# A change to a kernel

A Trainium2 kernel in raw Bass. Each change is traced through the code before it is run; then its result is given, and at the end why.

## The inputs

The reference program's inputs, by name, type and shape:

~~~text
L0_attn_x: float32 [8, 512, 128]
L0_attn_Wqkv: float32 [384, 128]
L0_attn_Wo: float32 [128, 128]
L0_attn_log_xi: float32 [16]
L0_attn_pi_gate_logit: float32 [16]
L0_attn_e_gate_logit: float32 [16]
L0_ffn_wqkv: float32 [2, 128, 1536]
L0_ffn_q_scale: float32 [2, 64]
L0_ffn_k_scale: float32 [2, 64]
L0_ffn_wo: float32 [2, 512, 128]
L0_ffn_ln_g: float32 [2, 128]
L0_ffn_ln_b: float32 [2, 128]
L0_ffn_w1: float32 [2, 128, 682]
L0_ffn_b1: float32 [2, 682]
L0_ffn_w2: float32 [2, 341, 128]
L0_ffn_b2: float32 [2, 128]
~~~

## The kernel

This version passes the check below. Parts that the changes do not touch are left out, as marked.

~~~python
from contextlib import ExitStack
import concourse.bass as bass
from concourse import mybir
F32 = mybir.dt.float32
BF16 = mybir.dt.bfloat16
I32 = mybir.dt.int32
ALU = mybir.AluOpType
ACT = mybir.ActivationFunctionType
AX = mybir.AxisListType
P = 128
SEQS, TOK, DM = 8, 512, 128
NT = TOK // P
AH, AD = 16, 8
PAIRS = AH // 2
LAYERS, FH, FD = 2, 8, 64
CH = FH // 2
WIN = 64
HID = int(DM * 4 * 2 / 3)
HCH = [(j * P, min(P, HID - j * P)) for j in range((HID + P - 1) // P)]
LNS = 2 + LAYERS
Q_PARTS, K_PARTS = (0, 0, 1, 1, 0, 2), (0, 1, 0, 1, 2, 0)
DECAY_ROW = len(Q_PARTS) * AD
MAX_ROW = DECAY_ROW + 6
K_SCORE, K_SHIFTED = MAX_ROW, MAX_ROW + 3
RSQRT_MAGIC = 0x5F3759DF
NEWTON = 3
RSQRT_STEPS = 2 + 3 * NEWTON
SECTION = {0: (0, 512), 1: (512, 384), 3: (896, 128), 2: (1024, 256)}
PT_COLS = 1280
PASS = [((0,), 0, 512), ((1, 3), 512, 512), ((2,), 1024, 256)]
GROUP = 4
GROUPS = AH // GROUP
ST_UNITS = len(PASS) * GROUP
A_SPREAD = 7
A_PROJ = 9
A_S = 22
S_UNITS = AH * NT
A_MAXT = A_S + S_UNITS // 2 + 1
A_ST = A_MAXT + 5
A_TAIL = A_ST + GROUPS * ST_UNITS
A_TICKS = A_TAIL + 17
F_RSQRT, F_QKT, F_ATT = 11, 13, 18
F_WO = F_ATT + 13
F_LN = F_WO + 2
F_MLP = F_LN + 7
F_LAYER = F_MLP + 7
F_TICKS = LAYERS * F_LAYER + 3
def merged():
    a = [0.3] * A_TICKS
    for k in range(S_UNITS // 2):
        a[A_S + k] = 0.7
    for k in range(GROUPS * ST_UNITS):
        a[A_ST + k] = 0.8
    f = [0.5] * F_TICKS
    for l in range(LAYERS):
        for k in range(1, 13):
            f[F_LAYER * l + k] = 1.5
        for k in range(13):
            f[F_LAYER * l + F_ATT + k] = 3.5
        for k in (F_WO, F_MLP, F_MLP + 1, F_MLP + 5):
            f[F_LAYER * l + k] = 3.0
    at = []
    for who, cost in (("A", a), ("F", f)):
        done, total = 0.0, sum(cost)
        for k, c in enumerate(cost):
            at.append((done / total, who, k))
            done += c
    return [(who, k) for _, who, k in sorted(at)]
def build(nc, x, consts, a_w, a_vec, f_w, f_vec, out):
    (ident_d, causal_d, band_d, posfreq_d, pos_d, sign_d, rope_d) = consts
    (awqk_d, awv_d, awo_d) = a_w
    (pi_gate_d, log_xi_d, e_gate_d) = a_vec
    (wqkv_d, wo_d, w1_d, w2_d) = f_w
    (qkscale_d, ln_gb_d, b1_d, b2_d) = f_vec
    with ExitStack() as ctx:
        def sb(name, shape, dt=F32):
            return ctx.enter_context(nc.sbuf_tensor(name, shape, dt))
        ident = sb("ident", [P, P])
        ident_b = sb("ident_b", [P, P], BF16)
        causal = sb("causal", [P, 2, P], BF16)
        band = sb("band", [P, 2, P], BF16)
        mean_w = sb("mean_w", [P, P])
        awqk = sb("awqk", [P, 4, P])
        awv = sb("awv", [P, P])
# ... lines 85 to 87 left out
        w1 = sb("w1", [P, LAYERS, 2 * HID])
        w2 = sb("w2", [P, LAYERS, len(HCH), P])
        ln_gb = sb("ln_gb", [P, LAYERS, 2])
        b1 = sb("b1", [P, LAYERS, 2, len(HCH)])
        b2 = sb("b2", [P, LAYERS])
        a_rot = sb("a_rot", [P, 4, TOK])
# ... lines 94 to 96 left out
        sign = sb("sign", [P, 1])
        dec = sb("dec", [AH, 8])
        x_in = sb("x_in", [P, NT, DM])
        xT = sb("xT", [P, TOK])
# ... lines 101 to 105 left out
        part = sb("part", [P, 2, 3, TOK], BF16)
        qP = sb("qP", [P, PAIRS, TOK], BF16)
        kP = sb("kP", [P, PAIRS, TOK], BF16)
        negm = sb("negm", [P, NT, 2, PAIRS])
        negm_r = sb("negm_r", [P, NT, 2, PAIRS])
# ... lines 111 to 138 left out
        qT = sb("qT", [P, CH, TOK])
        kT = sb("kT", [P, CH, WIN + TOK])
        v_own = sb("v_own", [P, NT, FH, FD + 1])
        v_cross = sb("v_cross", [P, NT, FH, FD + 1])
        nm = sb("nm", [P, 2, CH])
        rlf = sb("rlf", [P, 2, CH])
# ... lines 145 to 147 left out
        ps = ctx.enter_context(nc.psum_tensor("ps", [P, 8, 512], F32))
        F_BANKS = 5
        def fbank(n):
            return ps[:, 3 + n % F_BANKS, :]
        per_round = {}
        def sem(name, per):
            s = ctx.enter_context(nc.semaphore(name))
            per_round[id(s)] = per
            return s
        def after(s, rnd, n):
            return rnd * per_round[id(s)] + n
# ... lines 159 to 164 left out
        xT_ps = sem("xT_ps", 1)
        xT_sb = sem("xT_sb", 1)
        a_ln_mean = sem("a_ln_mean", 2)
        a_ln_cent = sem("a_ln_cent", 2)
        a_ln_sq = sem("a_ln_sq", 2)
        a_ln_var = sem("a_ln_var", 2)
        a_ln_rsqrt = sem("a_ln_rsqrt", 2 * RSQRT_STEPS)
        a_ln_spread = sem("a_ln_spread", 2)
        a_ln_out = sem("a_ln_out", 2)
        a_proj = sem("a_proj", 5)
        a_prod = sem("a_prod", 4)
        a_rot_sum = sem("a_rot_sum", 2)
        a_hi = sem("a_hi", 2)
        a_rest = sem("a_rest", 2)
        a_mid = sem("a_mid", 2)
        a_lo = sem("a_lo", 2)
        a_packed = sem("a_packed", 16 * 4 * len(Q_PARTS))
        a_v = sem("a_v", 1)
        a_s = sem("a_s", S_UNITS)
        a_max = sem("a_max", S_UNITS)
        a_maxparts = sem("a_maxparts", 4)
        a_maxT = sem("a_maxT", 1)
        a_maxT_sb = sem("a_maxT_sb", 1)
        a_max_in = sem("a_max_in", 32)
        a_st = sem("a_st", GROUPS * ST_UNITS)
        a_exp = sem("a_exp", GROUPS * ST_UNITS)
        a_pv = sem("a_pv", GROUPS)
        a_o_sb = sem("a_o_sb", GROUPS)
        a_oT = sem("a_oT", GROUPS)
        a_rl = sem("a_rl", GROUPS)
        a_norm = sem("a_norm", GROUPS)
        a_oN_T = sem("a_oN_T", 1)
        a_oA = sem("a_oA", 1)
        a_y = sem("a_y", 1)
        a_x1 = sem("a_x1", 1)
        res_kept = sem("res_kept", 1)
        f_shift = sem("f_shift", 4)
        f_proj = sem("f_proj", 3 * NT)
# ... lines 203 to 212 left out
        f_v = sem("f_v", NT)
        f_v_cross = sem("f_v_cross", 32)
        f_s = sem("f_s", 2 * NT)
        f_max = sem("f_max", 2 * NT)
# ... lines 217 to 269 left out
        def ring_bank(what):
            return ps[:, ring_at[what] % 2, :]
        MERGED = merged()
        ALONE_A = [("A", k) for k in range(A_TICKS)]
        ALONE_F = [("F", k) for k in range(F_TICKS)]
        N_CONST = 16 * (16 + 6 * LAYERS)
        block = ctx.enter_context(nc.Block())
        @block.sync
        def _(sp):
# ... lines 279 to 296 left out
            for side, (dst, row0) in enumerate(((qP, DECAY_ROW), (kP, DECAY_ROW + 3))):
                for par in range(2):
                    for p3 in range(3):
                        row = 64 * par + row0 + p3
                        sp.dma_start(dst[row:row + 1, :, :],
                                     part[PAIRS * par:PAIRS * par + PAIRS, side, p3, :]).then_inc(decay_in, 16)
            sp.wait_ge(decay_in, 16 * 12)
            def pack(i):
                for side, (dst, order) in enumerate(((qP, Q_PARTS), (kP, K_PARTS))):
                    sp.wait_ge(a_lo, after(a_lo, i, side + 1))
                    sp.wait_ge(a_mid, after(a_mid, i, side + 1))
                    sp.wait_ge(a_hi, after(a_hi, i, side + 1))
                    for par in range(2):
                        for seg, p3 in enumerate(order):
                            row = 64 * par + AD * seg
                            sp.dma_start(dst[row:row + AD, :, :],
                                         part[64 * par:64 * par + 64, side, p3, :]).then_inc(a_packed, 16)
            def pack_max(i):
                sp.wait_ge(a_maxT_sb, after(a_maxT_sb, i, 1))
                for par in range(2):
                    row = 64 * par + MAX_ROW
                    sp.dma_start(qP[row:row + 3, :, :], mT[3 * PAIRS * par:3 * PAIRS * (par + 1), :]).then_inc(a_max_in, 16)
            with sp.Fori(0, SEQS - 1) as i:
                pack(i)
# ... lines 321 to 356 left out
        def _(act):
# ... lines 358 to 367 left out
            def attention(k, i):
                if k == 1:
                    act.wait_ge(xT_ps, after(xT_ps, i, 1))
                    act.copy(xT[:], ps[:, 0, :]).then_inc(xT_sb, 1)
                if k == 4:
                    act.wait_ge(a_ln_cent, after(a_ln_cent, i, 1))
# ... lines 374 to 377 left out
                if k == A_PROJ + 3:
                    act.wait_ge(a_proj, after(a_proj, i, 5))
                    act.copy(vA[:, :, :, 0:AD], ps[:, 2, :].rearrange("p (t h d) -> p t h d", t=NT, h=AH)).then_inc(a_v, 1)
                if k == A_PROJ + 4:
                    act.wait_ge(a_rest, after(a_rest, i, 1))
# ... lines 383 to 388 left out
                if k == A_MAXT + 1:
                    act.wait_ge(a_maxT, after(a_maxT, i, 1))
                    act.copy(mT[:], ps[0:6 * PAIRS, 0, :]).then_inc(a_maxT_sb, 1)
                m = k - A_ST
                if 1 <= m <= GROUPS * ST_UNITS:
# ... lines 394 to 401 left out
                if n == 2 and 1 <= g <= GROUPS:
                    act.wait_ge(a_pv, after(a_pv, i, g))
                    if g >= 2:
                        act.wait_ge(a_oT, after(a_oT, i, g - 1))
                    act.copy(oP[:], ps[:, 2, :]).then_inc(a_o_sb, 1)
                if k == A_TAIL + 7:
                    act.wait_ge(a_oN_T, after(a_oN_T, i, 1))
                    act.copy(oA[:], ps[:, 2, :]).then_inc(a_oA, 1)
                if k == A_TAIL + 12:
                    act.wait_ge(a_ln_cent, after(a_ln_cent, i, 2))
                    act.activation(sq[:], xf[:], ACT.Square).then_inc(a_ln_sq, 1)
            def layers(k, i):
                l, k = divmod(k, F_LAYER)
                lay = i * LAYERS + l
                if l == LAYERS:
# ... lines 417 to 424 left out
                    u = k - 2
                    act.wait_ge(f_proj, after(f_proj, lay, u + 1))
                    if u >= 2:
                        act.wait_ge(f_ss, after(f_ss, lay, u - 1))
                    act.activation(sqf[:, u % 2, :], fbank(u), ACT.Square).then_inc(f_sq, 1)
                if 2 + 2 * NT <= k < 2 + 3 * NT:
                    u = k - 2
                    t = u - 2 * NT
                    act.wait_ge(f_proj, after(f_proj, lay, u + 1))
                    act.copy(v_own[:, t, :, 0:FD], fbank(u).rearrange("p (h d) -> p h d", h=FH)).then_inc(f_v, 1)
                if F_QKT < k <= F_QKT + NT:
                    for u in (2 * (k - F_QKT) - 2, 2 * (k - F_QKT) - 1):
                        act.wait_ge(f_qkT, after(f_qkT, lay, u + 1))
                        t = u % NT
                        dst = qT[:, :, P * t:P * t + P] if u < NT else kT[:, :, WIN + P * t:WIN + P * t + P]
                        act.copy(dst, fbank(3 * NT + u).rearrange("p (c q) -> p c q", c=CH)).then_inc(f_qkT_sb, 1)
                if k == F_QKT + 2:
                    act.wait_ge(f_v, after(f_v, lay, NT))
                    act.dma_start(v_cross[0:WIN, :, :, :], v_own[0:WIN, :, :, :]).then_inc(f_v_cross, 16)
                    act.dma_start(v_cross[WIN:P, 1:NT, :, :], v_own[WIN:P, 0:NT - 1, :, :]).then_inc(f_v_cross, 16)
                v = k - F_ATT
                if 1 <= v <= 2 * NT:
                    w = v - 1
                    act.wait_ge(f_shifted, after(f_shifted, lay, w + 1))
                    act.activation(ex[:, w % 2], ex[:, w % 2], ACT.Exp).then_inc(f_exp, 1)
                if 2 <= v < 2 + 2 * NT:
                    w = v - 2
                    act.wait_ge(f_pT, after(f_pT, lay, w + 1))
                    if w >= 2:
                        act.wait_ge(f_o, after(f_o, lay, w - 1))
                    act.copy(pTf[:, w % 2], fbank(2).rearrange("p (c q) -> p c q", c=CH)).then_inc(f_pT_sb, 1)
                if 6 <= v < 6 + 2 * NT and v % 2 == 0:
                    t = (v - 6) // 2
                    act.wait_ge(f_oT, after(f_oT, lay, t + 1))
                    act.copy(oT[:, :, P * t:P * t + P], fbank(4).rearrange("p (c q) -> p c q", c=CH)).then_inc(f_oT_sb, 1)
                if k == F_LN + 2:
                    act.wait_ge(f_ln_cent, after(f_ln_cent, lay, 1))
                    act.activation(sqf[:, 0, :], nT[:], ACT.Square).then_inc(f_ln_sq, 1)
                if k == F_MLP + 2:
                    for j, (_, w) in enumerate(HCH):
                        act.wait_ge(f_w1, after(f_w1, lay, j + 1))
                        act.activation(gel[0:w, j, :], fbank(3 + j)[0:w], ACT.Gelu, bias=b1[0:w, l, 1, j:j + 1]).then_inc(f_gelu, 1)
            for who, k in ALONE_A:
                attention(k, 0)
            with act.Fori(0, SEQS - 1) as i:
                for who, k in MERGED:
                    if who == "A":
                        attention(k, i + 1)
                    else:
                        layers(k, i)
            for who, k in ALONE_F:
                layers(k, SEQS - 1)
            act.wait_ge(y_out, 16 * (SEQS + 1))
        @block.vector
        def _(dve):
            pd = pre_dve
            cnt = [0]
            def link(ins):
                cnt[0] += 1
                ins.then_inc(pd, 1)
                dve.wait_ge(pd, cnt[0])
# ... lines 486 to 503 left out
            TWO_PI = 6.283185307179586
# ... lines 505 to 540 left out
            def a_products(i, units):
                for u in units:
                    dve.wait_ge(a_proj, after(a_proj, i, u + 1))
                    dve.tensor_tensor(prod[:, u, :], ps[:, (u + 1) % 3, :], a_rot[:, u, :], ALU.mult).then_inc(a_prod, 1)
            def a_rotated(i, side):
                dve.wait_ge(a_prod, after(a_prod, i, 2 * side + 2))
                dve.tensor_tensor(rot[:, side, :], prod[:, 2 * side, :], prod[:, 2 * side + 1, :], ALU.add).then_inc(a_rot_sum, 1)
            def a_remainder(i, side):
                dve.wait_ge(a_hi, after(a_hi, i, side + 1))
                dve.tensor_tensor(rot[:, side, :], rot[:, side, :], part[:, side, 0, :], ALU.subtract).then_inc(a_rest, 1)
            def a_lowest(i, side):
                dve.wait_ge(a_mid, after(a_mid, i, side + 1))
                dve.tensor_tensor(part[:, side, 2, :], rot[:, side, :], part[:, side, 1, :], ALU.subtract).then_inc(a_lo, 1)
            def attention(k, i, first):
                for n, (t0, src, dst) in enumerate(((0, xT, xn), (A_TAIL + 8, x1T, xf))):
                    if k == t0 + 3:
                        dve.wait_ge(a_ln_mean, after(a_ln_mean, i, n + 1))
                        if n and not first:
                            dve.wait_ge(f_mid, after(f_mid, (i - 1) * LAYERS, 1))
                        dve.tensor_tensor(dst[:], src[:], ps[:, 1, :], ALU.subtract).then_inc(a_ln_cent, 1)
                    if k == t0 + 6:
                        dve.wait_ge(a_ln_var, after(a_ln_var, i, n + 1))
                        dve.tensor_scalar(rstd[:, 0, :], ps[:, 1, 0:NT], 1e-5, None, ALU.add).then_inc(a_ln_rsqrt, 1)
                        rsqrt(dve, rstd[:, 1, :], rstd[:, 0, :], rstd[:, 2, :], a_ln_rsqrt, i, n * RSQRT_STEPS)
                    if k == t0 + 8:
                        dve.wait_ge(a_ln_spread, after(a_ln_spread, i, n + 1))
                        dve.wait_ge(a_ln_sq, after(a_ln_sq, i, n + 1))
                        dve.tensor_tensor(dst[:], dst[:], ps[:, 0, :], ALU.mult).then_inc(a_ln_out, 1)
                if k == A_PROJ + 1:
                    a_products(i, (0, 1))
                    a_rotated(i, 0)
                    a_products(i, (2,))
                if k == A_PROJ + 3:
                    a_remainder(i, 0)
                    a_products(i, (3,))
                    a_rotated(i, 1)
                if k == A_PROJ + 5:
                    a_lowest(i, 0)
                    a_remainder(i, 1)
                if k == A_PROJ + 7:
                    a_lowest(i, 1)
                if A_S <= k < A_S + S_UNITS // 2:
                    for u in (2 * (k - A_S), 2 * (k - A_S) + 1):
                        h, t = divmod(u, NT)
                        dve.wait_ge(a_s, after(a_s, i, u + 1))
                        dve.tensor_reduce(negm[:, t, h % 2, h // 2:h // 2 + 1], ps[:, u % 3, 0:P * (t + 1)], AX.X,
                                          ALU.max, negate=True).then_inc(a_max, 1)
                if k == A_MAXT - 1:
                    dve.wait_ge(a_max, after(a_max, i, S_UNITS))
                    dve.tensor_copy(negm_p[:, :, :, 0, :], negm[:]).then_inc(a_maxparts, 1)
                    dve.wait_ge(a_maxparts, after(a_maxparts, i, 1))
                    dve.tensor_tensor(negm_r[:], negm[:], negm_p[:, :, :, 0, :], ALU.subtract).then_inc(a_maxparts, 1)
                    dve.wait_ge(a_maxparts, after(a_maxparts, i, 2))
                    dve.tensor_copy(negm_p[:, :, :, 1, :], negm_r[:]).then_inc(a_maxparts, 1)
                    dve.wait_ge(a_maxparts, after(a_maxparts, i, 3))
                    dve.tensor_tensor(negm_p[:, :, :, 2, :], negm_r[:], negm_p[:, :, :, 1, :], ALU.subtract).then_inc(a_maxparts, 1)
                g, n = divmod(k - A_ST, ST_UNITS)
                if n == 5 and 1 <= g <= GROUPS:
                    g -= 1
                    dve.wait_ge(a_oT, after(a_oT, i, g + 1))
                    acc = ring_bank(("oT", g)).rearrange("p (t h d) -> p t h d", t=NT, h=GROUP)
                    dve.reciprocal(rl[:, g % 2], acc[:, :, :, AD]).then_inc(a_rl, 1)
                    dve.wait_ge(a_rl, after(a_rl, i, g + 1))
                    dve.tensor_tensor(oN[:, :, GROUP * g:GROUP * (g + 1), :], acc[:, :, :, 0:AD],
                                      rl[:, g % 2].unsqueeze(3).broadcast_to([P, NT, GROUP, AD]), ALU.mult).then_inc(a_norm, 1)
                if k == A_TAIL + 9:
                    dve.wait_ge(a_y, after(a_y, i, 1))
                    if not first:
                        dve.wait_ge(res_kept, after(res_kept, i - 1, 1))
                    dve.tensor_tensor(x1T[:], xT[:], ps[:, 0, :], ALU.add).then_inc(a_x1, 1)
            def shift(src):
                dve.tensor_copy(hT[0:64, :], src[0:64, :]).then_inc(f_shift, 1)
                dve.tensor_copy(hT[64:P, 1:TOK], src[64:P, 0:TOK - 1]).then_inc(f_shift, 1)
            def layers(k, i):
                l, k = divmod(k, F_LAYER)
                lay = i * LAYERS + l
                if l == LAYERS:
# ... lines 618 to 621 left out
                    return
                src = xf if l == 0 else cur
                if k == 0:
                    if l == 0:
                        dve.wait_ge(a_ln_out, after(a_ln_out, i, 2))
                    else:
                        dve.wait_ge(f_next, after(f_next, lay - 1, 1))
                    shift(src)
# ... lines 630 to 633 left out
                if 3 <= k < 3 + 2 * NT:
# ... lines 635 to 637 left out
                    dve.tensor_reduce(ss[:, 0, u, :], sqf[:, u % 2, :].rearrange("p (h d) -> p h d", h=FH),
                                      AX.X, ALU.add).then_inc(f_ss, 1)
                    if u >= 2:
                        dve.wait_ge(f_rope, after(f_rope, lay, u - 1))
# ... lines 642 to 650 left out
                if k == F_RSQRT:
                    dve.wait_ge(f_ss, after(f_ss, lay, 2 * NT))
                    flat = [ss[:, n].rearrange("p u h -> p (u h)") for n in range(3)]
                    dve.tensor_scalar(flat[0], flat[0], 1e-24, None, ALU.max).then_inc(f_rsqrt, 1)
                    rsqrt(dve, flat[1], flat[0], flat[2], f_rsqrt, lay, 0)
                if F_RSQRT < k <= F_RSQRT + NT:
# ... lines 657 to 676 left out
                if 0 <= v < 2 * NT:
                    dve.wait_ge(f_s, after(f_s, lay, v + 1))
                    sc = fbank(v % 2).rearrange("p (c k) -> p c k", c=CH)
                    dve.tensor_reduce(nm[:, v % 2], sc, AX.X, ALU.max, negate=True).then_inc(f_max, 1)
                    dve.wait_ge(f_max, after(f_max, lay, v + 1))
                    if v >= 2:
# ... lines 683 to 702 left out
                for j, (_, w) in enumerate(HCH):
                    if k == F_MLP + (3, 3, 4)[j]:
                        dve.wait_ge(f_w1, after(f_w1, lay, len(HCH) + j + 1))
                        dve.wait_ge(f_gelu, after(f_gelu, lay, j + 1))
                        dve.scalar_tensor_tensor(hid[0:w, j, :], fbank(3 + len(HCH) + j)[0:w], b1[0:w, l, 0, j:j + 1],
# ... lines 708 to 722 left out
        def _(pe):
            def transpose4(bank, src):
                for t in range(4):
                    last = pe.transpose(bank[:, P * t:P * t + P], src(t), ident[:])
                return last
            def variance(bank, squares):
                for t in range(NT):
                    last = pe.matmul(bank[:, t:t + 1], squares[:, P * t:P * t + P], mean_w[:, 0:1], start=True, stop=True)
                return last
            def spread(bank, y):
                for t in range(NT):
                    last = pe.matmul(bank[:, P * t:P * t + P], y[:, 1, t:t + 1].broadcast_to([P, P]), ident[:],
                                     start=True, stop=True)
                return last
# ... lines 737 to 739 left out
            def a_ring_free(i, what):
                n = ring_at[what]
                if n >= 2:
                    kind, m = ring[n - 2]
                    if kind == "st":
                        pe.wait_ge(a_exp, after(a_exp, i, m + 1))
                    else:
                        pe.wait_ge(a_norm, after(a_norm, i, m + 1))
            def a_values(i, g, j):
                col, w = SECTION[j]
                unit = [n for n, (tiles, _, _) in enumerate(PASS) if j in tiles][0]
                pe.wait_ge(a_exp, after(a_exp, i, ST_UNITS * g + GROUP * (unit + 1)))
                if j == 0 and g:
                    pe.wait_ge(a_o_sb, after(a_o_sb, i, g))
                for hh in range(GROUP):
                    last = pe.matmul(ps[32 * hh:32 * hh + 32, 2, P * j:TOK], vA[:, j, GROUP * g + hh, :],
                                     pT[:, hh, col:col + w], start=(j == 0), stop=(j == 2))
                if j == 2:
                    last.then_inc(a_pv, 1)
            def attention(k, i, first):
                if k == 0:
                    pe.wait_ge(x_loaded, after(x_loaded, i, 16))
                    if not first:
                        pe.wait_ge(a_ln_out, after(a_ln_out, i - 1, 2))
                    transpose4(ps[:, 0, :], lambda t: x_in[:, t, :]).then_inc(xT_ps, 1)
                for n, (t0, src) in enumerate(((0, xT), (A_TAIL + 8, x1T))):
                    if k == t0 + 2:
                        if n:
                            pe.wait_ge(a_x1, after(a_x1, i, 1))
                        else:
                            pe.wait_ge(xT_sb, after(xT_sb, i, 1))
                        pe.matmul(ps[:, 1, :], mean_w[:], src[:], start=True, stop=True).then_inc(a_ln_mean, 1)
                    if k == t0 + 5:
                        pe.wait_ge(a_ln_sq, after(a_ln_sq, i, n + 1))
                        variance(ps[:, 1, :], sq).then_inc(a_ln_var, 1)
                    if k == t0 + A_SPREAD:
                        pe.wait_ge(a_ln_rsqrt, after(a_ln_rsqrt, i, (n + 1) * RSQRT_STEPS))
                        spread(ps[:, 0, :], rstd).then_inc(a_ln_spread, 1)
                if k == A_PROJ:
                    pe.wait_ge(a_ln_out, after(a_ln_out, i, 1))
                    for u in range(3):
                        pe.matmul(ps[:, (u + 1) % 3, :], awqk[:, u, :], xn[:], start=True, stop=True).then_inc(a_proj, 1)
                if k == A_PROJ + 2:
                    pe.wait_ge(a_prod, after(a_prod, i, 2))
                    pe.matmul(ps[:, 1, :], awqk[:, 3, :], xn[:], start=True, stop=True).then_inc(a_proj, 1)
                    for t in range(NT):
                        last = pe.matmul(ps[:, 2, P * t:P * t + P], xn[:, P * t:P * t + P], awv[:], start=True, stop=True)
                    last.then_inc(a_proj, 1)
                if A_S <= k < A_S + S_UNITS // 2:
                    if k == A_S:
                        pe.wait_ge(a_packed, after(a_packed, i, 16 * 4 * len(Q_PARTS)))
                        pe.wait_ge(a_v, after(a_v, i, 1))
                    for u in (2 * (k - A_S), 2 * (k - A_S) + 1):
                        h, t = divmod(u, NT)
                        if u >= 3:
                            pe.wait_ge(a_max, after(a_max, i, u - 2))
                        rows = slice(64 * (h % 2), 64 * (h % 2) + K_SCORE)
                        pe.matmul(ps[:, u % 3, 0:P * (t + 1)], qP[rows, h // 2, P * t:P * t + P],
                                  kP[rows, h // 2, 0:P * (t + 1)], start=True, stop=False)
                        pe.matmul(ps[:, u % 3, P * t:P * t + P], ident_b[:], causal[:, 0, :],
                                  start=False, stop=True).then_inc(a_s, 1)
                if k == A_MAXT:
                    pe.wait_ge(a_maxparts, after(a_maxparts, i, 4))
                    for t in range(NT):
                        last = pe.matmul(ps[0:6 * PAIRS, 0, P * t:P * t + P], negm_p[:, t].rearrange("p a m h -> p (a m h)"),
                                         ident_b[:], start=True, stop=True)
                    last.then_inc(a_maxT, 1)
                m = k - A_ST
                g, n = divmod(m, ST_UNITS)
                if 0 <= m < GROUPS * ST_UNITS:
                    if m == 0:
                        pe.wait_ge(a_max_in, after(a_max_in, i, 32))
                    a_ring_free(i, ("st", m))
                    h = GROUP * g + n % GROUP
                    rows = slice(64 * (h % 2), 64 * (h % 2) + K_SHIFTED)
                    off = 0
                    for c, j in enumerate(PASS[n // GROUP][0]):
                        w = SECTION[j][1]
                        bank = ring_bank(("st", m))
                        pe.matmul(bank[:, off:off + w], kP[rows, h // 2, P * j:P * j + P], qP[rows, h // 2, P * j:TOK],
                                  start=(c == 0), stop=False, skip_group_check=True)
                        last = pe.matmul(bank[:, off:off + P], ident_b[:], causal[:, 1, :], start=False, stop=True,
                                         skip_group_check=True)
                        off += w
                    last.then_inc(a_st, 1)
                if n == 1 and 1 <= g <= GROUPS:
                    a_values(i, g - 1, 2)
# ... lines 827 to 832 left out
                if k == A_TAIL + 6:
                    pe.wait_ge(a_norm, after(a_norm, i, GROUPS))
                    transpose4(ps[:, 2, :], lambda t: oN[:, t].rearrange("p h d -> p (h d)")).then_inc(a_oN_T, 1)
                if k == A_TAIL + 8:
                    pe.wait_ge(a_oA, after(a_oA, i, 1))
                    pe.matmul(ps[:, 0, :], awo[:], oA[:], start=True, stop=True).then_inc(a_y, 1)
            def layers(k, i):
                l, k = divmod(k, F_LAYER)
                lay = i * LAYERS + l
                if l == LAYERS:
# ... lines 843 to 846 left out
                if 1 <= k < 1 + 3 * NT:
# ... lines 848 to 855 left out
                    pe.matmul(fbank(u), hT[:, P * t:P * t + P], wqkv[:, l, CH * P * kind:CH * P * (kind + 1)],
                              start=True, stop=True).then_inc(f_proj, 1)
                if F_QKT <= k < F_QKT + NT:
                    for u in (2 * (k - F_QKT), 2 * (k - F_QKT) + 1):
# ... lines 860 to 877 left out
                if 3 <= v < 3 + 2 * NT:
                    w = v - 3
                    t, par = divmod(w, 2)
                    pe.wait_ge(f_pT_sb, after(f_pT_sb, lay, w + 1))
                    if w == 0:
                        pe.wait_ge(f_v_cross, after(f_v_cross, lay, 32))
                    else:
                        pe.wait_ge(f_norm, after(f_norm, lay, w))
                    for c in range(CH):
                        h = 2 * c + par
                        cols = slice((FD + 1) * c, (FD + 1) * (c + 1))
                        pe.matmul(fbank(3)[0:64, cols], pTf[:, w % 2, c, 0:64], v_cross[:, t, h, :],
                                  start=True, stop=True, skip_group_check=True)
                        last = pe.matmul(fbank(3)[64:P, cols], pTf[:, w % 2, c, 64:P], v_own[:, t, h, :],
                                         start=True, stop=True, skip_group_check=True)
                    last.then_inc(f_o, 1)
                if 5 <= v < 5 + 2 * NT and v % 2:
                    t = (v - 5) // 2
                    pe.wait_ge(f_norm, after(f_norm, lay, 2 * t + 2))
                    if t:
                        pe.wait_ge(f_oT_sb, after(f_oT_sb, lay, t))
                    transpose4(fbank(4), lambda c: oS[:, t % 2, 2 * c:2 * c + 2, :].rearrange("p h d -> p (h d)")).then_inc(f_oT, 1)
                if 0 <= v < 2 * NT:
                    t, par = divmod(v, 2)
                    if v == 0:
                        pe.wait_ge(f_qkT_sb, after(f_qkT_sb, lay, 2 * NT))
                    if v >= 2:
                        pe.wait_ge(f_shifted, after(f_shifted, lay, v - 1))
                    bank = fbank(v % 2)
                    rows = slice(64 * par, 64 * par + 64)
                    pe.matmul(bank.rearrange("p (c k) -> p c k", c=CH), ident_b[:],
                              band[:, 0 if t else 1, :].unsqueeze(1).broadcast_to([P, CH, P]),
                              start=True, stop=False, skip_group_check=True)
                    for c in range(CH):
                        q0 = P * t
                        even, odd = bank[0:64, P * c:P * c + P], bank[64:P, P * c:P * c + P]
                        pe.matmul(even[:, 0:64], qT[rows, c, q0:q0 + 64], kT[rows, c, q0 + 64:q0 + 128],
                                  start=False, stop=True, skip_group_check=True)
                        pe.matmul(even[:, 64:128], qT[rows, c, q0:q0 + 64], kT[rows, c, q0:q0 + 64],
                                  start=False, stop=True, skip_group_check=True)
                        last = pe.matmul(odd, qT[rows, c, q0 + 64:q0 + 128], kT[rows, c, q0 + 64:q0 + 192],
                                         start=False, stop=True, skip_group_check=True)
                    last.then_inc(f_s, 1)
                if k == F_WO:
                    pe.wait_ge(f_oT_sb, after(f_oT_sb, lay, NT))
                    for c in range(CH):
                        last = pe.matmul(fbank(0), wo[:, l, c, :], oT[:, c, :], start=(c == 0), stop=(c == CH - 1))
                    last.then_inc(f_wo, 1)
                if k == F_LN:
                    pe.wait_ge(f_shift, after(f_shift, lay, 4))
                    pe.matmul(fbank(1), mean_w[:], hT[:], start=True, stop=True).then_inc(f_ln_mean, 1)
                if k == F_LN + 3:
                    pe.wait_ge(f_ln_sq, after(f_ln_sq, lay, 1))
                    variance(fbank(1), sqf[:, 0, :]).then_inc(f_ln_var, 1)
                if k == F_LN + 5:
                    pe.wait_ge(f_ln_rsqrt, after(f_ln_rsqrt, lay, RSQRT_STEPS))
                    spread(fbank(2), rstd_f).then_inc(f_ln_spread, 1)
                for n, j, when in ((0, 0, 0), (0, 1, 0), (0, 2, 0), (1, 0, 1), (1, 1, 1), (1, 2, 3)):
                    if k == F_MLP + when:
# ... lines 937 to 940 left out
                        if (n, j) == (1, 2):
                            pe.wait_ge(f_gelu, after(f_gelu, lay, 1))
                        pe.matmul(fbank(3 + len(HCH) * n + j)[0:w], w1[:, l, j0:j0 + w], nT[:],
                                  start=True, stop=True).then_inc(f_w1, 1)
                if k == F_MLP + 5:
                    pe.wait_ge(f_hid, after(f_hid, lay, len(HCH)))
                    for j, (_, w) in enumerate(HCH):
                        last = pe.matmul(fbank(4), w2[0:w, l, j, :], hid[0:w, j, :], start=(j == 0), stop=(j == len(HCH) - 1))
                    last.then_inc(f_w2, 1)
            for who, k in ALONE_A:
                attention(k, 0, True)
            with pe.Fori(0, SEQS - 1) as i:
                for who, k in MERGED:
                    if who == "A":
                        attention(k, i + 1, False)
                    else:
                        layers(k, i)
            for who, k in ALONE_F:
                layers(k, SEQS - 1)
def kernel(L0_attn_x, L0_attn_Wqkv, L0_attn_Wo, L0_attn_log_xi, L0_attn_pi_gate_logit,
           L0_attn_e_gate_logit, L0_ffn_wqkv, L0_ffn_q_scale, L0_ffn_k_scale, L0_ffn_wo,
           L0_ffn_ln_g, L0_ffn_ln_b, L0_ffn_w1, L0_ffn_b1, L0_ffn_w2, L0_ffn_b2):
    import math
    import numpy as np
    import concourse.bacc as bacc
    from concourse.bass_utils import run_bass_kernel_spmd
    f32 = np.float32
    rows = np.arange(P)
    par, dim, pair = rows // 64, (rows % 64) // PAIRS, rows % PAIRS
    head = 2 * pair + par
    order = np.array([2 * p + a for a in range(2) for p in range(PAIRS)])
    neg = f32(-1e30)
    q_, k_ = np.arange(P)[:, None], np.arange(P)[None, :]
    causal = np.stack([np.where(k_ <= q_, f32(0), neg), np.where(k_ >= q_, f32(0), neg)], 1).astype(f32)
    a, b = np.arange(WIN)[:, None], np.arange(WIN)[None, :]
    own, before = np.where(b <= a, f32(0), neg), np.where(b >= a, f32(0), neg)
    none = np.full((WIN, WIN), neg)
    band = np.stack([np.block([[own, before], [before, own]]), np.block([[own, none], [before, own]])], 1).astype(f32)
    kfrac = np.arange(0, AD, 2, dtype=f32) / f32(AD)
    inv = (f32(math.pi) ** (f32(1.0) - kfrac)).astype(f32)
    pos = np.arange(TOK, dtype=f32)
    posfreq = (pos[None, :] * inv[dim // 2][:, None]).astype(f32)
    sign = np.where(dim % 2 == 0, f32(-1), f32(1)).astype(f32)[:, None]
    half = np.arange(0, FD, 2, dtype=f32)
    inv_freq = (f32(1.0) / (f32(10000.0) ** (half / f32(FD)))).astype(f32)
    freqs = (pos[:, None] * inv_freq[None, :]).astype(f32)
    freqs = np.concatenate([freqs, freqs], -1).astype(np.float64)
    base = (half + f32(0.4 * FD)) / f32(1.4 * FD)
    power = (pos - f32(TOK // 2)) / f32(WIN // 2)
    scale = (base[None, :] ** power[:, None]).astype(f32)
    scale = np.concatenate([scale, scale], -1).astype(np.float64)
    rsign = np.where(np.arange(FD) < FD // 2, -1.0, 1.0)
    cos, sin = np.cos(freqs), np.sin(freqs) * rsign
    rope = np.stack([8.0 * cos * scale, 8.0 * sin * scale, cos / scale, sin / scale]).astype(f32)
    rope = rope.reshape(4, NT, P, FD).transpose(2, 0, 1, 3)
    W = np.asarray(L0_attn_Wqkv)
    at = head * AD + dim
    swapped = head * AD + (dim ^ 1)
    awqk = np.stack([W[at].T, W[swapped].T, W[DM + at].T, W[DM + swapped].T], 1)
    b1 = np.zeros((LAYERS, P, 2, len(HCH)), f32)
    for j, (j0, w) in enumerate(HCH):
        for s in range(2):
            b1[:, :w, s, j] = np.asarray(L0_ffn_b1)[:, HID * s + j0:HID * s + j0 + w]
    qk = np.stack([np.asarray(L0_ffn_q_scale), np.asarray(L0_ffn_k_scale)], 1)
    arrays = {
        "x": np.asarray(L0_attn_x),
        "ident": np.eye(P, dtype=f32), "causal": causal, "band": band, "posfreq": posfreq,
        "pos": np.broadcast_to(pos, (AH, TOK)), "sign": sign, "rope": rope,
        "awqk": awqk, "awv": W[2 * DM:].T, "awo": np.asarray(L0_attn_Wo).T,
        "pi_gate": np.asarray(L0_attn_pi_gate_logit)[head][:, None],
# ... lines 1011 to 1013 left out
        "w2": np.asarray(L0_ffn_w2), "qkscale": np.broadcast_to(qk[None], (P,) + qk.shape),
        "ln_gb": np.stack([np.asarray(L0_ffn_ln_g).T, np.asarray(L0_ffn_ln_b).T], 2), "b1": b1,
        "b2": np.asarray(L0_ffn_b2).T,
    }
    arrays = {f"in_{k}": np.ascontiguousarray(v) for k, v in arrays.items()}
    nc = bacc.Bacc("TRN2", target_bir_lowering=False, num_devices=1)
    d = {k[3:]: nc.dram_tensor(k, v.shape, mybir.dt.from_np(v.dtype), kind="ExternalInput").ap()
         for k, v in arrays.items()}
    out = nc.dram_tensor("out", (SEQS, TOK, DM), F32, kind="ExternalOutput").ap()
# ... lines 1023 to 1030 left out
~~~

## The check

Each version is built for the chip and then run in the instruction-level simulator with its race detector on. The run must end, and the outputs must be finite and agree with the reference within bounds. A version can fail by a data race, a semaphore race, a deadlock, NaN or inf, wrong values, a read of memory that it has not written, or a refusal by the build. The simulator fills memory that was never written with NaN and refuses most reads of bytes that still belong to an earlier tile.

## Change 1, to the kernel above

~~~diff
--- before.py
+++ after.py
@@ -33,9 +33,13 @@
 ST_UNITS = len(PASS) * GROUP
 A_SPREAD = 7
 A_PROJ = 9
-A_S = 22
-S_UNITS = AH * NT
-A_MAXT = A_S + S_UNITS // 2 + 1
+A_S = A_PROJ + 13
+S_SLOTS = [slot for h in (0, 1, 4, 5, 8, 9, 12, 13)
+           for slot in (((h, 3, 0),), ((h, 2, 0), (h, 0, 384)), ((h + 2, 3, 0),),
+                        ((h + 2, 2, 0), (h + 2, 0, 384)), ((h, 1, 0), (h + 2, 1, 256)))]
+SLOTS_PAIR = len(S_SLOTS) // PAIRS
+S_MAXIMA = [7 * (n // SLOTS_PAIR) + (1, 3, 4, 6, 7)[n % SLOTS_PAIR] for n in range(len(S_SLOTS))]
+A_MAXT = A_S + len(S_SLOTS) + 1
 A_ST = A_MAXT + 5
 A_TAIL = A_ST + GROUPS * ST_UNITS
 A_TICKS = A_TAIL + 17
@@ -45,25 +49,32 @@
 F_MLP = F_LN + 7
 F_LAYER = F_MLP + 7
 F_TICKS = LAYERS * F_LAYER + 3
+W_A, W_PACK, W_S, W_MAXT, W_ST = 0.9, 2.5, 0.8, 1.0, 0.8
+W_F, W_PROJ, W_ATT, W_MLP = 1.0, 1.5, 3.5, 2.0
+A_UNTIL = 0.97
 def merged():
-    a = [0.3] * A_TICKS
-    for k in range(S_UNITS // 2):
-        a[A_S + k] = 0.7
+    a = [W_A] * A_TICKS
+    for k in range(A_PROJ + 7, A_S + 1):
+        a[k] = W_PACK
+    for k in range(len(S_SLOTS)):
+        a[A_S + 1 + k] = W_S
+    for k in range(A_MAXT, A_ST + 1):
+        a[k] = W_MAXT
     for k in range(GROUPS * ST_UNITS):
-        a[A_ST + k] = 0.8
-    f = [0.5] * F_TICKS
+        a[A_ST + 1 + k] = W_ST
+    f = [W_F] * F_TICKS
     for l in range(LAYERS):
         for k in range(1, 13):
-            f[F_LAYER * l + k] = 1.5
+            f[F_LAYER * l + k] = W_PROJ
         for k in range(13):
-            f[F_LAYER * l + F_ATT + k] = 3.5
+            f[F_LAYER * l + F_ATT + k] = W_ATT
         for k in (F_WO, F_MLP, F_MLP + 1, F_MLP + 5):
-            f[F_LAYER * l + k] = 3.0
+            f[F_LAYER * l + k] = W_MLP
     at = []
-    for who, cost in (("A", a), ("F", f)):
+    for who, cost, until in (("A", a, A_UNTIL), ("F", f, 1.0)):
         done, total = 0.0, sum(cost)
         for k, c in enumerate(cost):
-            at.append((done / total, who, k))
+            at.append((until * done / total, who, k))
             done += c
     return [(who, k) for _, who, k in sorted(at)]
 def build(nc, x, consts, a_w, a_vec, f_w, f_vec, out):
@@ -180,8 +191,8 @@
         a_lo = sem("a_lo", 2)
         a_packed = sem("a_packed", 16 * 4 * len(Q_PARTS))
         a_v = sem("a_v", 1)
-        a_s = sem("a_s", S_UNITS)
-        a_max = sem("a_max", S_UNITS)
+        a_s = sem("a_s", len(S_SLOTS))
+        a_max = sem("a_max", S_MAXIMA[-1])
         a_maxparts = sem("a_maxparts", 4)
         a_maxT = sem("a_maxT", 1)
         a_maxT_sb = sem("a_maxT_sb", 1)
@@ -440,8 +451,8 @@
                         act.copy(dst, fbank(3 * NT + u).rearrange("p (c q) -> p c q", c=CH)).then_inc(f_qkT_sb, 1)
                 if k == F_QKT + 2:
                     act.wait_ge(f_v, after(f_v, lay, NT))
-                    act.dma_start(v_cross[0:WIN, :, :, :], v_own[0:WIN, :, :, :]).then_inc(f_v_cross, 16)
-                    act.dma_start(v_cross[WIN:P, 1:NT, :, :], v_own[WIN:P, 0:NT - 1, :, :]).then_inc(f_v_cross, 16)
+                    act.dma_start(v_cross[WIN:P, :, :, :], v_own[0:WIN, :, :, :]).then_inc(f_v_cross, 16)
+                    act.dma_start(v_cross[0:WIN, 1:NT, :, :], v_own[WIN:P, 0:NT - 1, :, :]).then_inc(f_v_cross, 16)
                 v = k - F_ATT
                 if 1 <= v <= 2 * NT:
                     w = v - 1
@@ -579,14 +590,20 @@
                     a_remainder(i, 1)
                 if k == A_PROJ + 7:
                     a_lowest(i, 1)
-                if A_S <= k < A_S + S_UNITS // 2:
-                    for u in (2 * (k - A_S), 2 * (k - A_S) + 1):
-                        h, t = divmod(u, NT)
-                        dve.wait_ge(a_s, after(a_s, i, u + 1))
-                        dve.tensor_reduce(negm[:, t, h % 2, h // 2:h // 2 + 1], ps[:, u % 3, 0:P * (t + 1)], AX.X,
+                if A_S <= k < A_S + len(S_SLOTS):
+                    n = k - A_S
+                    bank = ps[:, n % 3, :]
+                    h = S_SLOTS[n][0][0]
+                    dve.wait_ge(a_s, after(a_s, i, n + 1))
+                    if n % SLOTS_PAIR == SLOTS_PAIR - 1:
+                        dve.tensor_reduce(negm[:, 1, h % 2, h // 2:h // 2 + 2], bank.rearrange("p (a k) -> p a k", a=2), AX.X,
                                           ALU.max, negate=True).then_inc(a_max, 1)
+                    else:
+                        for h, t, off in S_SLOTS[n]:
+                            dve.tensor_reduce(negm[:, t, h % 2, h // 2:h // 2 + 1], bank[:, off:off + P * (t + 1)], AX.X,
+                                              ALU.max, negate=True).then_inc(a_max, 1)
                 if k == A_MAXT - 1:
-                    dve.wait_ge(a_max, after(a_max, i, S_UNITS))
+                    dve.wait_ge(a_max, after(a_max, i, S_MAXIMA[-1]))
                     dve.tensor_copy(negm_p[:, :, :, 0, :], negm[:]).then_inc(a_maxparts, 1)
                     dve.wait_ge(a_maxparts, after(a_maxparts, i, 1))
                     dve.tensor_tensor(negm_r[:], negm[:], negm_p[:, :, :, 0, :], ALU.subtract).then_inc(a_maxparts, 1)
@@ -785,19 +802,21 @@
                     for t in range(NT):
                         last = pe.matmul(ps[:, 2, P * t:P * t + P], xn[:, P * t:P * t + P], awv[:], start=True, stop=True)
                     last.then_inc(a_proj, 1)
-                if A_S <= k < A_S + S_UNITS // 2:
-                    if k == A_S:
+                if A_S <= k < A_S + len(S_SLOTS):
+                    n = k - A_S
+                    if n == 0:
                         pe.wait_ge(a_packed, after(a_packed, i, 16 * 4 * len(Q_PARTS)))
                         pe.wait_ge(a_v, after(a_v, i, 1))
-                    for u in (2 * (k - A_S), 2 * (k - A_S) + 1):
-                        h, t = divmod(u, NT)
-                        if u >= 3:
-                            pe.wait_ge(a_max, after(a_max, i, u - 2))
+                    if n >= 3:
+                        pe.wait_ge(a_max, after(a_max, i, S_MAXIMA[n - 3]))
+                    bank = ps[:, n % 3, :]
+                    for h, t, off in S_SLOTS[n]:
                         rows = slice(64 * (h % 2), 64 * (h % 2) + K_SCORE)
-                        pe.matmul(ps[:, u % 3, 0:P * (t + 1)], qP[rows, h // 2, P * t:P * t + P],
-                                  kP[rows, h // 2, 0:P * (t + 1)], start=True, stop=False)
-                        pe.matmul(ps[:, u % 3, P * t:P * t + P], ident_b[:], causal[:, 0, :],
-                                  start=False, stop=True).then_inc(a_s, 1)
+                        pe.matmul(bank[:, off:off + P * (t + 1)], qP[rows, h // 2, P * t:P * t + P],
+                                  kP[rows, h // 2, 0:P * (t + 1)], start=True, stop=False, skip_group_check=True)
+                        last = pe.matmul(bank[:, off + P * t:off + P * t + P], ident_b[:], causal[:, 0, :],
+                                         start=False, stop=True, skip_group_check=True)
+                    last.then_inc(a_s, 1)
                 if k == A_MAXT:
                     pe.wait_ge(a_maxparts, after(a_maxparts, i, 4))
                     for t in range(NT):
@@ -911,9 +930,7 @@
                     for c in range(CH):
                         q0 = P * t
                         even, odd = bank[0:64, P * c:P * c + P], bank[64:P, P * c:P * c + P]
-                        pe.matmul(even[:, 0:64], qT[rows, c, q0:q0 + 64], kT[rows, c, q0 + 64:q0 + 128],
-                                  start=False, stop=True, skip_group_check=True)
-                        pe.matmul(even[:, 64:128], qT[rows, c, q0:q0 + 64], kT[rows, c, q0:q0 + 64],
+                        pe.matmul(even, qT[rows, c, q0:q0 + 64], kT[rows, c, q0:q0 + 128],
                                   start=False, stop=True, skip_group_check=True)
                         last = pe.matmul(odd, qT[rows, c, q0 + 64:q0 + 128], kT[rows, c, q0 + 64:q0 + 192],
                                          start=False, stop=True, skip_group_check=True)
@@ -975,7 +992,7 @@
     a, b = np.arange(WIN)[:, None], np.arange(WIN)[None, :]
     own, before = np.where(b <= a, f32(0), neg), np.where(b >= a, f32(0), neg)
     none = np.full((WIN, WIN), neg)
-    band = np.stack([np.block([[own, before], [before, own]]), np.block([[own, none], [before, own]])], 1).astype(f32)
+    band = np.stack([np.block([[before, own], [before, own]]), np.block([[none, own], [before, own]])], 1).astype(f32)
     kfrac = np.arange(0, AD, 2, dtype=f32) / f32(AD)
     inv = (f32(math.pi) ** (f32(1.0) - kfrac)).astype(f32)
     pos = np.arange(TOK, dtype=f32)
~~~

### Trace

1. The hunks, in order.
 - Constants: `S_UNITS` goes; `S_SLOTS`, `SLOTS_PAIR`, `S_MAXIMA` come; `A_MAXT`, `A_ST`, `A_TAIL`, `A_TICKS` move.
 - `merged()`: new weights, and A is compressed to 0.97 of the span.
 - Semaphores: the per-round counts of `a_s` and `a_max`.
 - ACT: both DMAs into `v_cross` swap destination halves.
 - DVE: maxima per slot, from PSUM banks 0-2 into `negm`.
 - PE: scores per slot into banks 0-2, with `skip_group_check`.
 - PE window attention: two even-half matmuls become one over `kT[rows, c, q0:q0 + 128]`.
 - Host: the first block row of `band` is reordered.

2. Slot table. Eight base heads with five slots each give 40, so `SLOTS_PAIR = len(S_SLOTS) // PAIRS` = 5. The heads 0,1,4,5,8,9,12,13 plus each `h + 2` cover all 16. For h=0 the slots are (0,3) at columns 0:512; (0,2) at 0:384 with (0,0) at 384:512; (2,3); (2,2) with (2,0); (0,1) at 0:256 with (2,1) at 256:512. Each head gets t=0..3 once, and no slot passes 512 columns, one bank.

3. Counts. The maxima per slot are 1,2,1,2,1, cumulatively 1,3,4,6,7, which is the tuple used. The last entry is 7*7+7 = 56, and `sem("a_max", S_MAXIMA[-1])` carries it. `a_s` gets one increment per slot, 40, through `last.then_inc(a_s, 1)`. DVE waits for n+1, at most 40. Rounds therefore line up under `after`.

4. Can PE overwrite a bank that DVE still reads? n=3 waits for `S_MAXIMA[0]` = 1, slot 0's only reduction. n=4 reuses bank 1 and waits for 3, both reductions of slot 1. n=20 waits for `S_MAXIMA[17]` = 21+4 = 25, exactly all through slot 17. n=39 waits for `S_MAXIMA[36]` = 49+3 = 52. The wait always includes the last read of that bank, and only DVE increments `a_max`. No collision remains there.

5. Entry and exit of the phase. At n=0 `a_packed` depends through `a_lo`, `a_rest` and `a_rot_sum` on all four products, so the projection banks have been read; `a_v` covers bank 2. At the end, DVE waits for `S_MAXIMA[-1]` at `A_MAXT - 1` = 62, the tick after the last slot tick 61. PE then waits for `a_maxparts` 4 before writing bank 0. `negm` is complete, and the later uses of banks 1 and 2 follow the same wait on PE.

6. Do two groups in one bank spoil each other? In slot 1 the second `start=True` clears the has_written bits of the whole bank. The Trainium skill's PSUM page says only bits are cleared, not data, so the question is whether group one still has an accumulate to come. Its causal matmul on columns 256:384 is issued before the second score matmul, and matmuls complete in program order on TensorE. Group two then sets the bits of 384:512 and adds its mask there. Slot 4 does likewise with 0:256 (mask at 128:256) and 256:512 (mask at 384:512). Both groups finish whole.

7. Row tiles in a shared bank. Scores use rows 0:54 or 64:118 by `h % 2`. Partners in a slot are h with h, or h with h+2, hence the same parity and row position. The full-height mask matmul lies between two scores. The pairing brings no two different half-height row positions into one bank concurrently; the next user of the bank is behind step 4's wait.

8. Shapes of the reductions. For slot 4 with h=1, `negm[:, 1, 1, 0:2]` is [P,2]; `bank.rearrange("p (a k) -> p a k", a=2)` is [P,2,256], reduced over X to [P,2]. The entries are pairs 0 and 1 at parity 1, heads 1 and 3, matching `S_SLOTS`. For h=13 it is pairs 6:8, heads 13 and 15. The other outputs are [P,1]. One PSUM input and an fp32 SBUF output suit VectorE.

9. Merge order. `A_MAXT` = 63, `A_ST` = 68, `A_TAIL` = 116, `A_TICKS` = 133; the largest weighted index is `A_ST+1+47` = 116, in range. The A total is 28.8+17.5+32+6+38.4 = 122.7. F has `F_LAYER` = 47, 89.5 per layer, total 182. Could the new order make an engine wait for its own future? The visible A waits on F are `f_mid` of layer 0 at `A_TAIL + 11` and `res_kept` at `A_TAIL + 9`. The first sits near 0.97*117.3/122.7 = 0.93, past layer 0's end at 0.49.

10. `res_kept` is incremented in left-out lines. `A_TAIL+9` is now at about 0.913, and F's final ticks begin at 0.983. Under the old weights they were at about 0.968 and 0.991, so the final ticks lay behind that wait already; what remains is whether the producer lies between 0.913 and 0.968, deep in layer 1. `x1T` is fully formed before layer 0 starts, so this is unlikely, but the line is unseen. F waits on A at layer 0 through `a_ln_out` of the previous merged trip, which is already issued. No cycle appears in print.

11. Window geometry. `kT` has offset WIN, so columns q0:q0+64 hold the 64 tokens before the tile and q0+64:q0+128 the tile's first half. The single even matmul therefore yields [before, own], 128 columns into `even`. The mask is `[before, own]`, and `[none, own]` for t=0 via `band[:, 0 if t else 1, :]`. The odd row keeps `[before, own]`, matching `kT` at q0+64:q0+192. The band matmul has set the bits of all these columns, so scores add. The t=0 read of `kT` columns 0:64 existed before, in the removed second matmul.

12. Values must follow the new key order. `v_cross[WIN:P, t]` now takes `v_own[0:WIN, t]`, the own keys on partitions 64:128. `v_cross[0:WIN, t]` takes `v_own[WIN:P, t-1]`, the previous half. PE multiplies `pTf[:, w % 2, c, 0:64]`, whose partitions run [before, own]. Order agrees. The total is still 2*16 = 32 per layer, and PE waits for 32. Reuse in the next layer follows `f_v`, hence `f_proj` of that layer, issued on PE after the old reads.

13. Who writes `v_cross[0:WIN, 0]`? Neither DMA does: the second starts at tile 1. Formerly the uncovered block was `v_cross[WIN:P, 0]`. PE reads all 128 partitions at t=0, and a zero probability does not cancel a NaN. The old code read its uncovered block too, so an initial write must exist in the left-out set-up. If it spans all partitions of tile 0, the new block is covered; if only WIN:P, PE reads memory that was never written. That line is not printed and no hunk edits it. This remains open, and no printed line establishes a failure.

14. Names. All visible `S_UNITS` uses are replaced: `A_MAXT`, `merged`, both semaphores, DVE twice, PE. A hidden use would be a name error, but nothing printed points to one. SBUF sizes do not change.

15. Weighing. No certain fault was found. The riskiest new access is PE's read of `v_cross[0:WIN, 0]`, which relies on an unseen initial write; that read of memory never written would fail first if that write is narrow. For the slot banks, `pe.wait_ge(a_max, after(a_max, i, S_MAXIMA[n - 3]))` closes reuse. The key, mask and value order change consistently, so the forecast is a pass.

Verdict before the run: it passes the check (chance of passing: 78 in 100).

### Result

The version passed the check.

## Why change 1 passed

A near version failed with a data race:

~~~text
PsumBankConflict: PSUM bank conflict (core 0): PE WRITE(ps) and the earlier PE WRITE(ps) both use PSUM bank 1, partitions 0-31, and nothing orders them: the earlier instruction is PE instruction #34 and engine PE is only synchronized with PE instructions through #27. PSUM collision: two Tensor Engine matmuls from different row tiles (stationary operands at SBUF partitions 0 and 64, tiling mode 64x128) write the same PSUM bank quadrant (partitions 0-127 and 0-127) without ordering. The PE array runs different row tiles of one tiling mode concurrently; on trn2 this is NRT error 1004 (PSUM_COLLISION) at 4 or more fp32 columns per matmul and silently wrong sums at 1-2 columns.
[cut]
~~~

From that version to this one:

~~~diff
--- before.py
+++ after.py
@@ -35,7 +35,7 @@
 A_PROJ = 9
 A_S = A_PROJ + 13
-S_SLOTS = [slot for h in range(0, AH, 2)
-           for slot in (((h, 3, 0),), ((h, 2, 0), (h, 0, 384)), ((h + 1, 3, 0),),
-                        ((h + 1, 2, 0), (h + 1, 0, 384)), ((h, 1, 0), (h + 1, 1, 256)))]
+S_SLOTS = [slot for h in (0, 1, 4, 5, 8, 9, 12, 13)
+           for slot in (((h, 3, 0),), ((h, 2, 0), (h, 0, 384)), ((h + 2, 3, 0),),
+                        ((h + 2, 2, 0), (h + 2, 0, 384)), ((h, 1, 0), (h + 2, 1, 256)))]
 SLOTS_PAIR = len(S_SLOTS) // PAIRS
 S_MAXIMA = [7 * (n // SLOTS_PAIR) + (1, 3, 4, 6, 7)[n % SLOTS_PAIR] for n in range(len(S_SLOTS))]
@@ -594,12 +594,12 @@
                     n = k - A_S
                     bank = ps[:, n % 3, :]
-                    pair = n // SLOTS_PAIR
+                    h = S_SLOTS[n][0][0]
                     dve.wait_ge(a_s, after(a_s, i, n + 1))
                     if n % SLOTS_PAIR == SLOTS_PAIR - 1:
-                        dve.tensor_reduce(negm[:, 1, :, pair], bank.rearrange("p (a k) -> p a k", a=2), AX.X,
+                        dve.tensor_reduce(negm[:, 1, h % 2, h // 2:h // 2 + 2], bank.rearrange("p (a k) -> p a k", a=2), AX.X,
                                           ALU.max, negate=True).then_inc(a_max, 1)
                     else:
                         for h, t, off in S_SLOTS[n]:
-                            dve.tensor_reduce(negm[:, t, h % 2, pair:pair + 1], bank[:, off:off + P * (t + 1)], AX.X,
+                            dve.tensor_reduce(negm[:, t, h % 2, h // 2:h // 2 + 1], bank[:, off:off + P * (t + 1)], AX.X,
                                               ALU.max, negate=True).then_inc(a_max, 1)
                 if k == A_MAXT - 1:
~~~

The easiest place to break is the shared score bank. Each slot may hold two score matmuls, and their stationary `qP` operand starts at partition 0 or 64 by `rows = slice(64 * (h % 2), ...)`. The safe line is `for h in (0, 1, 4, 5, 8, 9, 12, 13)` with partners `h + 2`: both heads in `((h, 1, 0), (h + 2, 1, 256))` have one parity, so one row tile.

The near version paired `((h, 1, 0), (h + 1, 1, 256))`, heads of opposite parity. Its fifth slot is n=4, bank 4 % 3 = 1, and the message names bank 1, stationary partitions 0 and 64, mode 64x128. Only such a fifth slot puts both row tiles into one bank with no wait between them, so the two colliding writes are the two score matmuls of one such slot; the message gives the id of the earlier one, #34, but not of the later one. The full-height mask matmul issued between them did not count as ordering.

The deciding rule is in the message and in the Trainium skill's PSUM page: different row tiles must not write one bank × quadrant at once. The kernel before the change gave each unit its own bank turn, with `a_max` between turns. Here `pe.wait_ge(a_max, after(a_max, i, S_MAXIMA[n - 3]))` does that between slots.

On a chip. No chip run of this version is shown, and a pass in the simulator leaves that open.

The trace in hindsight. The forecast was right, and step 7 decided it: "h with h, or h with h+2, hence the same parity". The near run shows that parity carries that step, since the mask matmul it also mentions was present there and the collision was still reported. Step 6 closes the has_written risk and step 4 the bank reuse; both recount correctly, with 25 at n=20 and 52 at n=39. Steps 10 and 13 rested on left-out lines: the `res_kept` producer and the first write of `v_cross[0:WIN, 0]`. Step 5's link through `a_rot_sum` also leans on an unprinted wait, and step 14 on there being no hidden `S_UNITS`. The pass settles these for the simulator: no deadlock, NaN or build error arose.

To carry over. When several matmul groups are packed into one PSUM bank × quadrant with no wait between them, check that all their stationary operands of one tiling mode start at the same row-tile partition; a full-height matmul issued between two different row tiles was not accepted as ordering here.
